# Weight loads of the attention stage: their grouping over semaphores and the waits on them

A Trainium2 kernel in raw Bass, reviewed for correctness before it was run.

## The reference

~~~python
import numpy as np
import jax
import jax.numpy as jnp
def _softmax(x, axis=-1):
    return jax.nn.softmax(x, axis=axis)
def _gelu(x):
    return jax.nn.gelu(x, approximate=True)
def _silu(x):
    return jax.nn.silu(x)
def _sigmoid(x):
    return jax.nn.sigmoid(x)
def _layernorm(x, axis=-1, eps=1e-05):
    m = jnp.mean(x, axis=axis, keepdims=True)
    v = jnp.var(x, axis=axis, keepdims=True)
    return (x - m) / jnp.sqrt(v + eps)
def _scatter_add(tgt, idx, src, axis=0):
    return tgt.at[idx].add(src)
def _segment_sum(src, seg, n):
    return jax.ops.segment_sum(src, seg, n)
kernel_name = 'mk_conv_seq_d2_conv_nchw192_r2_618e9b'
def setup_inputs(seed: int=0):
    np.random.seed(seed)
    _w = jnp.asarray
    def _rec_inputs():
        import jax
        import jax.numpy as jnp
        _gk = jax.random.key(seed)
        x = -0.0005963 + 1.001 * jax.random.normal(jax.random.fold_in(_gk, 1), (4, 96, 32, 32), jnp.float32)
        return x
    x = _rec_inputs()
    def _L0_conv_setup():
        import jax, jax.numpy as jnp
        import numpy as np
        D_MODEL = 96
        D_STATE = 16
        D_CONV = 4
        EXPAND = 2
        D_INNER = EXPAND * D_MODEL
        DT_RANK = (D_MODEL + 15) // 16
        B_SZ, H_IMG, W_IMG = (4, 32, 32)
        LN_EPS = 1e-05
        def _mamba(x, W_in, conv_w, conv_b, W_xproj, W_dt, b_dt, A_log, D, W_out):
            Bb, L, _ = x.shape
            xz = x @ W_in
            xr, z = jnp.split(xz, 2, axis=-1)
            xc = jnp.transpose(xr, (0, 2, 1))
            xc = jax.lax.conv_general_dilated(xc, conv_w[:, None, :], (1,), [(D_CONV - 1, 0)], dimension_numbers=('NCH', 'OIH', 'NCH'), feature_group_count=D_INNER)
            xr = jax.nn.silu(jnp.transpose(xc + conv_b[None, :, None], (0, 2, 1)))
            dbl = xr @ W_xproj
            dt = jax.nn.softplus(dbl[..., :DT_RANK] @ W_dt + b_dt)
            Bm = dbl[..., DT_RANK:DT_RANK + D_STATE]
            Cm = dbl[..., DT_RANK + D_STATE:]
            A = -jnp.exp(A_log)
            def step(h, inp):
                dt_t, B_t, C_t, x_t = inp
                h = jnp.exp(dt_t[:, :, None] * A) * h + (dt_t * x_t)[:, :, None] * B_t[:, None, :]
                y_t = jnp.einsum('ben,bn->be', h, C_t)
                return (h, y_t)
            h0 = jnp.zeros((Bb, D_INNER, D_STATE), x.dtype)
            xs = (dt.transpose(1, 0, 2), Bm.transpose(1, 0, 2), Cm.transpose(1, 0, 2), xr.transpose(1, 0, 2))
            _, ys = jax.lax.scan(step, h0, xs)
            y = ys.transpose(1, 0, 2) + xr * D
            y = y * jax.nn.silu(z)
            return y @ W_out
        key = jax.random.key(seed)
        ks = jax.random.split(key, 8)
        s = lambda k, shape, sc: jax.random.normal(k, shape, jnp.float32) * sc
        dt_bias = float(np.log(np.expm1(0.01)))
        return {'x': jax.random.normal(ks[0], (B_SZ, D_MODEL, H_IMG, W_IMG), jnp.float32), 'gamma': jnp.ones((D_MODEL,), jnp.float32), 'beta': jnp.zeros((D_MODEL,), jnp.float32), 'W_in': s(ks[1], (D_MODEL, 2 * D_INNER), 0.05), 'conv_w': s(ks[2], (D_INNER, D_CONV), 0.3), 'conv_b': jnp.zeros((D_INNER,), jnp.float32), 'W_xproj': s(ks[3], (D_INNER, DT_RANK + 2 * D_STATE), 0.05), 'W_dt': s(ks[4], (DT_RANK, D_INNER), 0.1), 'b_dt': jnp.full((D_INNER,), dt_bias, jnp.float32), 'A_log': jnp.log(jnp.tile(jnp.arange(1, D_STATE + 1, dtype=jnp.float32), (D_INNER, 1))), 'D': jnp.ones((D_INNER,), jnp.float32), 'W_out': s(ks[5], (D_INNER, D_MODEL), 0.05)}
    _L0_conv_all = _L0_conv_setup()
    _L0_conv_in = {k: v for k, v in _L0_conv_all.items() if k in ('gamma', 'beta', 'W_in', 'conv_w', 'conv_b', 'W_xproj', 'W_dt', 'b_dt', 'A_log', 'D', 'W_out')}
    del _L0_conv_all
    def _L1_conv_setup():
        import jax, jax.numpy as jnp
        import numpy as np
        DIM = 96
        HEADS = 6
        HD = DIM // HEADS
        WIN = 7
        K = WIN * WIN
        B, H, W = (4, 56, 56)
        EPS = 1e-05
        PAD = WIN // 2
        def _conv1x1(x, w, b):
            return jnp.einsum('bchw,oc->bohw', x, w) + b[None, :, None, None]
        key = jax.random.key(seed)
        ks = jax.random.split(key, 8)
        def n(k, shape, scale=0.02):
            return jax.random.normal(k, shape, dtype=jnp.float32) * scale
        return {'x': jax.random.normal(ks[0], (B, DIM, H, W), dtype=jnp.float32), 'bn_gamma': jnp.ones((DIM,), jnp.float32), 'bn_beta': jnp.zeros((DIM,), jnp.float32), 'qkv_w': n(ks[1], (3 * DIM, DIM)), 'qkv_b': jnp.zeros((3 * DIM,), jnp.float32), 'dm_w': n(ks[2], (K, 2 * HD, WIN, WIN)), 'dm_b': jnp.zeros((K,), jnp.float32), 'rel_bias': n(ks[3], (K, HEADS)), 'proj_w': n(ks[4], (DIM, DIM)), 'proj_b': jnp.zeros((DIM,), jnp.float32), 'c1_w': n(ks[5], (4 * DIM, DIM)), 'c1_b': jnp.zeros((4 * DIM,), jnp.float32), 'c2_w': n(ks[6], (DIM, 4 * DIM)), 'c2_b': jnp.zeros((DIM,), jnp.float32)}
    _L1_conv_all = _L1_conv_setup()
    _L1_conv_in = {k: v for k, v in _L1_conv_all.items() if k in ('bn_gamma', 'bn_beta', 'qkv_w', 'qkv_b', 'dm_w', 'dm_b', 'rel_bias', 'proj_w', 'proj_b', 'c1_w', 'c1_b', 'c2_w', 'c2_b')}
    del _L1_conv_all
    return {'x': x, 'L0_conv_gamma': _L0_conv_in['gamma'], 'L0_conv_beta': _L0_conv_in['beta'], 'L0_conv_W_in': _L0_conv_in['W_in'], 'L0_conv_conv_w': _L0_conv_in['conv_w'], 'L0_conv_conv_b': _L0_conv_in['conv_b'], 'L0_conv_W_xproj': _L0_conv_in['W_xproj'], 'L0_conv_W_dt': _L0_conv_in['W_dt'], 'L0_conv_b_dt': _L0_conv_in['b_dt'], 'L0_conv_A_log': _L0_conv_in['A_log'], 'L0_conv_D': _L0_conv_in['D'], 'L0_conv_W_out': _L0_conv_in['W_out'], 'L1_conv_bn_gamma': _L1_conv_in['bn_gamma'], 'L1_conv_bn_beta': _L1_conv_in['bn_beta'], 'L1_conv_qkv_w': _L1_conv_in['qkv_w'], 'L1_conv_qkv_b': _L1_conv_in['qkv_b'], 'L1_conv_dm_w': _L1_conv_in['dm_w'], 'L1_conv_dm_b': _L1_conv_in['dm_b'], 'L1_conv_rel_bias': _L1_conv_in['rel_bias'], 'L1_conv_proj_w': _L1_conv_in['proj_w'], 'L1_conv_proj_b': _L1_conv_in['proj_b'], 'L1_conv_c1_w': _L1_conv_in['c1_w'], 'L1_conv_c1_b': _L1_conv_in['c1_b'], 'L1_conv_c2_w': _L1_conv_in['c2_w'], 'L1_conv_c2_b': _L1_conv_in['c2_b']}
def reference(x, L0_conv_gamma, L0_conv_beta, L0_conv_W_in, L0_conv_conv_w, L0_conv_conv_b, L0_conv_W_xproj, L0_conv_W_dt, L0_conv_b_dt, L0_conv_A_log, L0_conv_D, L0_conv_W_out, L1_conv_bn_gamma, L1_conv_bn_beta, L1_conv_qkv_w, L1_conv_qkv_b, L1_conv_dm_w, L1_conv_dm_b, L1_conv_rel_bias, L1_conv_proj_w, L1_conv_proj_b, L1_conv_c1_w, L1_conv_c1_b, L1_conv_c2_w, L1_conv_c2_b):
    import jax
    import jax.numpy as jnp
    def _L0_conv_ref(x, gamma, beta, W_in, conv_w, conv_b, W_xproj, W_dt, b_dt, A_log, D, W_out):
        import jax, jax.numpy as jnp
        import numpy as np
        D_MODEL = 96
        D_STATE = 16
        D_CONV = 4
        EXPAND = 2
        D_INNER = EXPAND * D_MODEL
        DT_RANK = (D_MODEL + 15) // 16
        B_SZ, H_IMG, W_IMG = (4, 32, 32)
        LN_EPS = 1e-05
        def _mamba(x, W_in, conv_w, conv_b, W_xproj, W_dt, b_dt, A_log, D, W_out):
            Bb, L, _ = x.shape
            xz = x @ W_in
            xr, z = jnp.split(xz, 2, axis=-1)
            xc = jnp.transpose(xr, (0, 2, 1))
            xc = jax.lax.conv_general_dilated(xc, conv_w[:, None, :], (1,), [(D_CONV - 1, 0)], dimension_numbers=('NCH', 'OIH', 'NCH'), feature_group_count=D_INNER)
            xr = jax.nn.silu(jnp.transpose(xc + conv_b[None, :, None], (0, 2, 1)))
            dbl = xr @ W_xproj
            dt = jax.nn.softplus(dbl[..., :DT_RANK] @ W_dt + b_dt)
            Bm = dbl[..., DT_RANK:DT_RANK + D_STATE]
            Cm = dbl[..., DT_RANK + D_STATE:]
            A = -jnp.exp(A_log)
            def step(h, inp):
                dt_t, B_t, C_t, x_t = inp
                h = jnp.exp(dt_t[:, :, None] * A) * h + (dt_t * x_t)[:, :, None] * B_t[:, None, :]
                y_t = jnp.einsum('ben,bn->be', h, C_t)
                return (h, y_t)
            h0 = jnp.zeros((Bb, D_INNER, D_STATE), x.dtype)
            xs = (dt.transpose(1, 0, 2), Bm.transpose(1, 0, 2), Cm.transpose(1, 0, 2), xr.transpose(1, 0, 2))
            _, ys = jax.lax.scan(step, h0, xs)
            y = ys.transpose(1, 0, 2) + xr * D
            y = y * jax.nn.silu(z)
            return y @ W_out
        Bb, C, Hh, Ww = x.shape
        x_flat = x.reshape(Bb, C, Hh * Ww).transpose(0, 2, 1)
        mu = x_flat.mean(-1, keepdims=True)
        var = ((x_flat - mu) ** 2).mean(-1, keepdims=True)
        x_norm = (x_flat - mu) * jax.lax.rsqrt(var + LN_EPS) * gamma + beta
        x_in = jnp.concatenate([x_norm, x_norm[:, ::-1]], axis=0)
        out2 = _mamba(x_in, W_in, conv_w, conv_b, W_xproj, W_dt, b_dt, A_log, D, W_out)
        out_fwd, out_rev = (out2[:Bb], out2[Bb:, ::-1])
        out = (out_fwd + out_rev) * 0.5 + x_flat
        return out.transpose(0, 2, 1).reshape(Bb, C, Hh, Ww)
    def _L1_conv_ref(x, bn_gamma, bn_beta, qkv_w, qkv_b, dm_w, dm_b, rel_bias, proj_w, proj_b, c1_w, c1_b, c2_w, c2_b):
        import jax, jax.numpy as jnp
        import numpy as np
        DIM = 96
        HEADS = 6
        HD = DIM // HEADS
        WIN = 7
        K = WIN * WIN
        B, H, W = (4, 56, 56)
        EPS = 1e-05
        PAD = WIN // 2
        def _conv1x1(x, w, b):
            return jnp.einsum('bchw,oc->bohw', x, w) + b[None, :, None, None]
        Bx, C, Hx, Wx = x.shape
        shortcut = x
        mean = jnp.mean(x, axis=(0, 2, 3), keepdims=True)
        var = jnp.var(x, axis=(0, 2, 3), keepdims=True)
        xn = (x - mean) * jax.lax.rsqrt(var + EPS)
        xn = xn * bn_gamma[None, :, None, None] + bn_beta[None, :, None, None]
        qkv = _conv1x1(xn, qkv_w, qkv_b).reshape(Bx, 3, HEADS, HD, Hx, Wx)
        q, k, v = (qkv[:, 0], qkv[:, 1], qkv[:, 2])
        scale = HD ** (-0.5)
        qk = jnp.concatenate([(q * scale).reshape(Bx * HEADS, HD, Hx, Wx), k.reshape(Bx * HEADS, HD, Hx, Wx)], axis=1)
        attn = jax.lax.conv_general_dilated(qk, dm_w, (1, 1), [(PAD, PAD), (PAD, PAD)], dimension_numbers=('NCHW', 'OIHW', 'NCHW')) + dm_b[None, :, None, None]
        attn = attn.reshape(Bx, HEADS, K, Hx, Wx)
        attn = attn + rel_bias.T[None, :, :, None, None]
        attn = jax.nn.softmax(attn, axis=2)
        patches = jax.lax.conv_general_dilated_patches(v.reshape(Bx * HEADS, HD, Hx, Wx), (WIN, WIN), (1, 1), [(PAD, PAD), (PAD, PAD)], dimension_numbers=('NCHW', 'OIHW', 'NCHW'))
        patches = patches.reshape(Bx, HEADS, HD, K, Hx, Wx)
        out = jnp.einsum('bnckhw,bnkhw->bnchw', patches, attn).reshape(Bx, C, Hx, Wx)
        out = _conv1x1(out, proj_w, proj_b)
        x1 = shortcut + out
        h = _conv1x1(x1, c1_w, c1_b)
        h = jax.nn.gelu(h, approximate=False)
        h = _conv1x1(h, c2_w, c2_b)
        return x1 + h
    def _gn(v, G=32, eps=1e-05):
        B_, C_, H_, W_ = v.shape
        g = v.reshape(B_, G, C_ // G, H_, W_)
        m = jnp.mean(g, axis=(2, 3, 4), keepdims=True)
        s = jnp.var(g, axis=(2, 3, 4), keepdims=True)
        return ((g - m) / jnp.sqrt(s + eps)).reshape(v.shape)
    def _ln_c(v, eps=1e-06):
        m = jnp.mean(v, axis=1, keepdims=True)
        s = jnp.var(v, axis=1, keepdims=True)
        return (v - m) / jnp.sqrt(s + eps)
    def _ln_t(v, eps=1e-05):
        m = jnp.mean(v, axis=-1, keepdims=True)
        s = jnp.var(v, axis=-1, keepdims=True)
        return (v - m) / jnp.sqrt(s + eps)
    def _to_tokens(v):
        B_, C_, H_, W_ = v.shape
        return v.reshape(B_, C_, H_ * W_).transpose(0, 2, 1)
    def _from_tokens(t, like):
        B_, C_, H_, W_ = like.shape
        return t.transpose(0, 2, 1).reshape(B_, C_, H_, W_)
    x = _L0_conv_ref(x, L0_conv_gamma, L0_conv_beta, L0_conv_W_in, L0_conv_conv_w, L0_conv_conv_b, L0_conv_W_xproj, L0_conv_W_dt, L0_conv_b_dt, L0_conv_A_log, L0_conv_D, L0_conv_W_out)
    x = _L1_conv_ref(x, L1_conv_bn_gamma, L1_conv_bn_beta, L1_conv_qkv_w, L1_conv_qkv_b, L1_conv_dm_w, L1_conv_dm_b, L1_conv_rel_bias, L1_conv_proj_w, L1_conv_proj_b, L1_conv_c1_w, L1_conv_c1_b, L1_conv_c2_w, L1_conv_c2_b)
    return x
_drawn_inputs = setup_inputs
def setup_inputs(seed=0):
    import zlib
    import numpy as np
    out = dict(_drawn_inputs(seed))
    spreads = {'L0_conv_gamma': (1.0, 0.6),
     'L0_conv_beta': (0.0, 0.8),
     'L0_conv_conv_b': (0.0, 0.8),
     'L0_conv_b_dt': (-4.600165843963623, 0.6),
     'L0_conv_D': (1.0, 0.6),
     'L1_conv_bn_gamma': (1.0, 0.6),
     'L1_conv_bn_beta': (0.0, 0.8),
     'L1_conv_qkv_b': (0.0, 0.412),
     'L1_conv_dm_b': (0.0, 0.8),
     'L1_conv_proj_b': (0.0, 0.401),
     'L1_conv_c1_b': (0.0, 1.308),
     'L1_conv_c2_b': (0.0, 0.316)}
    factors = {'L0_conv_W_xproj': 8.0,
     'L0_conv_W_dt': 8.0,
     'L0_conv_A_log': 8.0,
     'L1_conv_qkv_w': 8.0,
     'L1_conv_dm_w': 8.0,
     'L1_conv_rel_bias': 41.604,
     'L1_conv_proj_w': 3.295}
    for name, (base, spread) in spreads.items():
        noise = np.random.default_rng([zlib.crc32(name.encode()), seed]).standard_normal(out[name].shape)
        drawn = base * np.exp(spread * noise) if base else spread * noise
        out[name] = jnp.asarray(drawn.astype(out[name].dtype))
    for name, factor in factors.items():
        out[name] = (out[name] * factor).astype(out[name].dtype)
    return out
~~~

## The kernel before

This version failed with a semaphore race:

~~~text
SemaphoreRace: DVE (I-7117) waits for semaphore $140 l1_loaded1 >= 112, which can be met by SP (I-5438) (incremented it to 64), SP (I-5439) (incremented it to 80), SP (I-5440) (incremented it to 96), SP (I-5441) (incremented it to 112) and also by SP (I-5457) (incremented it to 128), SP (I-5458) (incremented it to 144), SP (I-5459) (incremented it to 160), SP (I-5460) (incremented it to 176): on hardware the wait may pass after either.
~~~

Parts that the change does not touch are left out, as marked.

~~~python
from contextlib import ExitStack
import concourse.bass as bass
from concourse import mybir
import numpy as np
F32 = mybir.dt.float32
BF16 = mybir.dt.bfloat16
ALU = mybir.AluOpType
ACT = mybir.ActivationFunctionType
AX = mybir.AxisListType
B, C, H, W = 4, 96, 32, 32
L = H * W
HALF = L // 2
E_IN, N_ST, RANK, TAPS = 192, 16, 6, 4
PAD = TAPS - 1
E_LO, E_HI = 128, E_IN - 128
PAIR_ROWS = E_HI
LN_EPS = 1e-5
A_RING, H_RING, HC_RING, C_RING, SUM_LAG = 3, 3, 4, 4, 3
ROWS = 3 * 2 * N_ST + RANK
LOADS = [4, 7, 12, 8]
HEADS, HD, WIN = 6, 16, 7
K2 = WIN * WIN
R = WIN // 2
HP = H + 2 * R
V_ROW = HD * HP
IMAGES = B * HEADS
PAIRS = IMAGES // 2
TILES = IMAGES // 4
HH = HP // 2
X4_RING = 4
G_BANKS = 2
BN_EPS = 1e-5
BN_VAR, BN_DONE = 2 * B + 1, 2 * B + 7
L1_LOADS = [7, 13]
DVE_ROWS = (4, 4, 4, 4, 4, 4)
DVE_MLP = {(4, 0): ((0, 0),), (4, 1): ((0, 8),), (4, 2): ((1, 0),), (4, 3): ((1, 8),), (5, 2): ((2, 0),),
           (5, 3): ((2, 8),)}
EXP_AFTER = (1, 3, 6, 8, 10)
LAST_TILE = [(HEADS * b + HEADS - 1) // 4 for b in range(B)]
def scan_order(ap, direction):
    return ap if direction == 0 else ap[:, ::-1]
def cols(th, n=HALF):
    return slice(th * n, (th + 1) * n)
TILE_ORDER = [("L", 0, 0), ("L", 1, 0), ("H", 0, 0), ("L", 0, 1), ("L", 1, 1), ("H", 0, 1),
              ("L", 2, 0), ("H", 1, 0), ("L", 3, 0), ("L", 2, 1), ("H", 1, 1), ("L", 3, 1)]
N_TILES = len(TILE_ORDER)
UNITS = N_TILES * N_ST
XR_SLOT = (0, 1, 2, 3, 4, 5, 3, 6, 0, 4, 1, 5)
XR_TILES = 7
STEPS = {"conv": TAPS, "xp": 2}
FIRST = [("cen", 0), ("var", 0), ("cen", 1), ("var", 1), ("conv", 0), ("conv", 2), ("xp", 0, 0), ("dt", 0),
         ("conv", 1)]
PLAN = [
    (0, "xp", 1, 0, 0), (2, "xp", 1, 0, 1), (5, "dt", 1, 0), (6, "dt", 1, 1), (7, "conv", 3, 0), (11, "conv", 3, 1),
    (15, "conv", 5, 0), (19, "dt", 2, 0), (20, "dt", 2, 1), (20, "conv", 5, 1), (25, "xp", 0, 1, 0),
    (27, "xp", 0, 1, 1), (29, "conv", 4, 0), (33, "dt", 3, 0), (34, "dt", 3, 1), (35, "conv", 4, 1),
    (40, "xp", 1, 1, 0), (42, "xp", 1, 1, 1), (44, "z", 0, 0), (45, "z", 0, 1), (46, "cen", 2, 0), (47, "cen", 2, 1),
    (49, "var", 2, 0), (50, "var", 2, 1), (51, "dt", 4, 0), (52, "dt", 4, 1), (53, "cen", 3, 0), (54, "cen", 3, 1),
    (56, "var", 3, 0), (57, "var", 3, 1), (58, "conv", 6, 0), (62, "conv", 6, 1), (66, "dt", 5, 0), (67, "dt", 5, 1),
    (68, "conv", 7, 0), (72, "conv", 7, 1), (76, "z", 1, 0), (77, "z", 1, 1), (78, "out", 0, 0, 0),
    (79, "out", 0, 0, 1), (79, "xp", 2, 0, 0), (81, "xp", 2, 0, 1), (84, "dt", 6, 0), (85, "dt", 6, 1),
    (86, "z", 2, 0), (87, "z", 2, 1), (88, "conv", 8, 0), (92, "conv", 8, 1), (97, "xp", 3, 0, 0), (99, "xp", 3, 0, 1),
    (101, "dt", 7, 0), (102, "dt", 7, 1), (103, "out", 1, 1, 0), (104, "out", 1, 1, 1), (105, "out", 2, 0, 0),
    (106, "out", 2, 0, 1), (107, "out", 2, 1, 0), (108, "out", 2, 1, 1), (109, "conv", 9, 0), (113, "dt", 8, 0),
    (114, "dt", 8, 1), (115, "conv", 9, 1), (119, "conv", 10, 0), (123, "conv", 10, 1), (128, "xp", 2, 1, 0),
    (130, "xp", 2, 1, 1), (133, "dt", 9, 0), (134, "dt", 9, 1), (135, "conv", 11, 0), (139, "conv", 11, 1),
    (144, "xp", 3, 1, 0), (146, "xp", 3, 1, 1), (149, "dt", 10, 0), (150, "dt", 10, 1), (151, "z", 3, 0),
    (152, "z", 3, 1), (162, "dt", 11, 0), (163, "dt", 11, 1), (166, "z", 4, 0), (167, "z", 4, 1),
    (168, "out", 3, 2, 0), (169, "out", 3, 2, 1), (182, "z", 5, 0), (183, "z", 5, 1), (184, "out", 4, 2, 0),
    (185, "out", 4, 2, 1), (186, "out", 4, 3, 0), (187, "out", 4, 3, 1)]
LAST = [("out", 5, 3, 0), ("out", 5, 3, 1)]
JOBS = [f + (th,) for f in FIRST for th in range(2)] + [p[1:] for p in PLAN] + LAST
DONE_AT = {p[1:]: p[0] + STEPS.get(p[1], 1) for p in PLAN}
CONVS = [j[1] for j in JOBS if j[0] == "conv" and j[2] == 0]
SEQS = [j[1:3] for j in JOBS if j[0] == "xp" and j[3] == 0]
SKIP_AT = (42, 60, 75, 142, 158, 171)
def group_tiles(g):
    return 6 * (g // 3) + g % 3, 6 * (g // 3) + g % 3 + 3
# ... lines 79 to 87 left out
def mamba(nc, t, x1, c_d):
    with ExitStack() as ctx:
        def sb(name, shape, dt=F32):
            return ctx.enter_context(nc.sbuf_tensor(name, shape, dt))
        def ps(name, shape):
            return ctx.enter_context(nc.psum_tensor(name, shape, F32))
        def sem(name):
            return ctx.enter_context(nc.semaphore(name))
# ... lines 96 to 126 left out
        f_ps = ps("f_ps", [128, 2, HALF])
        loaded = [sem(f"loaded{i}") for i in range(4)]
        set_up = sem("set_up")
        a_exp = sem("a_exp")
# ... lines 131 to 162 left out
        def left(eng, n):
            same = [j for j in JOBS[:n] if (j[0] == "out") == (JOBS[n - 1][0] == "out")]
            eng.wait_ge(left_dve if JOBS[n - 1][0] == "out" else left_act, len(same))
        def xr_of(t):
            return xr[:, XR_SLOT[t], :]
# ... lines 168 to 170 left out
        def _(sp):
# ... lines 172 to 188 left out
            ]
            assert [len(g) for g in groups] == LOADS
            for group, done in zip(groups, loaded):
                for dst, src in group:
                    sp.dma_start(dst, src).then_inc(done, 16)
            for k in range(UNITS):
                tile, n = divmod(k, N_ST)
# ... lines 196 to 209 left out
        def c_loads(k):
            return sum(len(tile_seqs(i // N_ST)) for i in range(k % C_RING, k + 1, C_RING))
        @block.tensor
        def _(pe):
# ... lines 214 to 310 left out
            def sum_states(k):
# ... lines 312 to 328 left out
                mm.then_inc(summed, 1)
            pe.wait_ge(loaded[0], 16 * LOADS[0])
            for name, b in FIRST[0:4]:
                if name == "cen" and b == 1:
                    pe.wait_ge(loaded[1], 16 * LOADS[1])
                for th in range(2):
                    norm_job(name, b, th)
            pe.wait_ge(set_up, 3)
            for tile in (0, 2):
                for th in range(2):
                    for j in range(TAPS):
                        conv_job(tile, th, j)
            pe.wait_ge(loaded[2], 16 * LOADS[2])
            for th in range(2):
                for part in range(2):
# ... lines 344 to 350 left out
            spread_b(0)
            pe.wait_ge(loaded[3], 16 * LOADS[3])
            for k in range(UNITS):
                spread_b(k + 1)
# ... lines 355 to 362 left out
        def _(act):
            def leave(job, out, src, func=ACT.Identity, **kw):
                act.wait_ge(job_done, J(*job))
                nc.scalar.activation(out, src, func, **kw).then_inc(left_act, 1)
            def xi(b, s):
                return xn[:, b, PAD + s.start:PAD + s.stop]
# ... lines 369 to 478 left out
            def copy_y(k):
                tile, n = divmod(k - SUM_LAG, N_ST)
                if n == 0 and 0 < tile <= N_TILES and TILE_ORDER[tile - 1][2] == 0:
# ... lines 482 to 486 left out
                    nc.scalar.activation(y[:, g % 3, :], y_ps[:, :], ACT.Copy).then_inc(y_copied, 1)
            act.wait_ge(loaded[0], 16 * LOADS[0])
            act.wait_ge(set_up, 1)
            nc.scalar.preload_act_table_set("natural_log_exp_and_others")
# ... lines 491 to 499 left out
            affine(1)
            act.wait_ge(loaded[2], 16 * LOADS[2])
            nc.scalar.activation(a_neg[:, :, :], a_neg[:, :, :], ACT.Exp).then_inc(a_exp, 1)
            act.wait_ge(set_up, 3)
# ... lines 504 to 600 left out
        def _(dve):
# ... lines 602 to 642 left out
            nc.vector.memset(norm[:, 2:3], LN_EPS).then_inc(set_up, 1)
            dve.wait_ge(loaded[1], 16 * LOADS[1])
            for part in range(2):
                j = slice(2 * part, 2 * part + 2)
# ... lines 647 to 649 left out
            for b in range(2):
                scale_norm(nc.vector, dve, b)
            dve.wait_ge(loaded[2], 16 * LOADS[2])
            nc.vector.tensor_copy(pick[:, :, :], pick_f.unsqueeze(2).broadcast_to([ROWS - RANK, N_ST, 128]))\
                .then_inc(set_up, 1)
# ... lines 655 to 662 left out
            lowest(nc.vector, dve, 0)
            dve.wait_ge(loaded[3], 16 * LOADS[3])
            for k in range(UNITS):
                times_b(k)
# ... lines 667 to 669 left out
            for _, *job in LAST:
                add_out(*job)
            left(dve, len(JOBS))
def attention(nc, t, x1, scratch):
    scores_d, v_d, o_d, qk_d = scratch
    with ExitStack() as ctx:
        def sb(name, shape, dt=F32):
            return ctx.enter_context(nc.sbuf_tensor(name, shape, dt))
        def ps(name, shape):
            return ctx.enter_context(nc.psum_tensor(name, shape, F32))
        def sem(name):
            return ctx.enter_context(nc.semaphore(name))
        qkv_w = sb("qkv_w", [C, 3 * C])
        qkv_s = sb("qkv_s", [C, 3 * C])
        qkv_b = sb("qkv_b", [128, 3])
        qkv_bias = sb("qkv_bias", [128, 3])
        qkv_scale = sb("qkv_scale", [128, 3])
        bn = sb("bn", [C, 3])
        bn_stats = sb("bn_stats", [C, 2 * B, nc.vector.BN_STATS_DIM])
        bn_mv = sb("bn_mv", [C, nc.vector.BN_AGGR_DIM])
        bn_scale, bn_shift = sb("bn_scale", [C, 1]), sb("bn_shift", [C, 1])
        w_even = sb("w_even", [128, WIN, 64])
        w_odd = sb("w_odd", [128, WIN, 64])
        w_both = sb("w_both", [128, WIN, 64])
        eye = sb("eye", [128, 128])
        rel = sb("rel", [128, HEADS // 2])
        dm_b = sb("dm_b", [128, 1])
        proj_w, proj_b = sb("proj_w", [C, C]), sb("proj_b", [C, 1])
        c1_w, c1_b = sb("c1_w", [C, 4 * C]), sb("c1_b", [128, 3])
        c2_w, c2_b = sb("c2_w", [128, 3, C]), sb("c2_b", [C, 1])
        qk = sb("qk", [128, 2, 4, HH, HP])
        v = sb("v", [C, 2, H, HP])
        x4 = sb("x4", [128, X4_RING, 3, H // 2, HP])
        sc = sb("sc", [128, 2, 3, HALF])
        at = sb("at", [128, 2, K2, W])
        den = sb("den", [128, 2, W])
        vw = sb("vw", [128, 2, WIN, HD, HP])
        prod_v = sb("prod_v", [128, WIN, HD, W])
        prod_p = sb("prod_p", [128, WIN, HD, W])
        zeros = prod_p[0:IMAGES].rearrange("p k c x -> p (k c x)")[:, 0:R * V_ROW]
        acc_p = sb("acc_p", [128, HD, W])
        o_t = sb("o_t", [128, HD, W])
        o = sb("o", [C, L])
        up = sb("up", [128, 3, L])
        sc_ps = ps("sc_ps", [128, 2, HALF])
        e_ps = ps("e_ps", [128, 2 * HALF])
        acc_ps = ps("acc_ps", [128, 2 * HALF])
        g_ps = ps("g_ps", [128, G_BANKS, HALF])
        mx = e_ps[:, 2 * HALF - W:]
        acc_v = acc_ps.rearrange("p (k c x) -> p k c x", k=2, x=W)
        loaded = [sem(f"l1_loaded{i}") for i in range(2)]
        padded = sem("padded")
        zeroed = sem("zeroed")
        bn_step = sem("bn_step")
        rel_ready = sem("rel_ready")
        w_ready = sem("w_ready")
        job_done = sem("g_done")
        left_act = sem("left_act")
        left_dve = sem("left_dve")
        differed = sem("differed")
        odd_stored = [sem(f"odd_stored{m}") for m in range(2)]
        dif_stored = [sem(f"dif_stored{m}") for m in range(2)]
        odd_in = [sem(f"odd_in{i}") for i in range(2)]
        dif_in = [sem(f"dif_in{i}") for i in range(2)]
        scored = sem("scored")
        sc_out = sem("sc_out")
        sc_stored = [sem(f"sc_stored{i}") for i in range(2)]
        sides = sem("sides")
        v_stored = [sem(f"v_stored{b}") for b in range(B)]
        at_in = [sem(f"at_in{i}") for i in range(2)]
        vw_in = [sem(f"vw_in{i}") for i in range(2)]
        soft = sem("soft")
        less = sem("less")
        exped = sem("exped")
        e_copied = sem("e_copied")
        pv = sem("pv")
        pp = sem("pp")
        normed = sem("normed")
        o_stored = sem("o_stored")
        o_in = sem("o_in")
        out_s = sem("out_stored")
        block = ctx.enter_context(nc.Block())
        def pv_before(j):
            return sum(5 * n + 2 for n in DVE_ROWS[:j])
        def row_start(j, r):
            return pv_before(j) + 5 * r
        def pp_before(j):
            return sum(5 * (WIN - n) - 1 for n in DVE_ROWS[:j])
        def e_rows(lo, hi):
            return e_ps[:, WIN * W * lo:WIN * W * hi].rearrange("p (k x) -> p k x", x=W)
        def job_list():
            seq = [("bias", 0), ("qkv", 0, 0), ("qkv", 0, 1), ("bias", 1), ("qkv", 0, 2), ("qkv", 0, 3), ("bias", 2),
                   ("qkv", 0, 4), ("qkv", 0, 5)]
            seq += [("qkv", b, i) for b in range(1, B) for i in range(6)]
            seq += [("mlp", b, i) for b in range(B) for i in range(10)]
            return {name: n + 1 for n, name in enumerate(seq)}
        JOB = job_list()
        def by_dve(name):
            return name[0] == "bias" or name[0] == "mlp" and name[2] not in range(2, 8)
        def left(eng, name):
            mine = [n for n in JOB if by_dve(n) == by_dve(name)]
            eng.wait_ge(left_dve if by_dve(name) else left_act, mine.index(name) + 1)
        def load_odd(eng, image):
            b, hd = divmod(image, HEADS)
            p, slot = image // 2, image % X4_RING
            eng.wait_ge(odd_stored[hd // 4], 16 * (b + 1))
            src = qk_d[image, 0, 0]
            eng.dma_start(x4[:, slot, 0, :, :].rearrange("p y x -> p (y x)"),
                          bass.AP(src.tensor, src.offset, [[HP, 4], [3 * HH * HP, 2 * HD], [1, H // 2 * HP]]))\
                .then_inc(odd_in[p % 2], 16)
        def load_dif(eng, image):
            b, hd = divmod(image, HEADS)
            p, slot = image // 2, image % X4_RING
            eng.wait_ge(dif_stored[hd // 4], 16 * (b + 1))
            for plane, taps in ((1, 4), (2, 3)):
                src = qk_d[image, 0, plane]
                eng.dma_start(x4[0:32 * taps, slot, plane, :, :].rearrange("p y x -> p (y x)"),
                              bass.AP(src.tensor, src.offset, [[HP, taps], [3 * HH * HP, 2 * HD], [1, H // 2 * HP]]))\
                    .then_inc(dif_in[p % 2], 16)
        @block.sync
        def _(sp):
            first = [(qkv_w[:, :], t["qkv_w"]), (qkv_b[:, 0:1], t["qkv_b"][0:128]),
                     (qkv_b[0:64, 1:2], t["qkv_b"][128:192]), (qkv_b[0:C, 2:3], t["qkv_b"][192:288]),
                     (qkv_scale[:, :], t["qkv_scale"]), (bn[:, 0:1], t["bn_gamma"]), (bn[:, 1:2], t["bn_beta"])]
            second = [(w_even[:, :, 0:K2], t["dm_w"][0:128]), (w_odd[0:96, :, 0:K2], t["dm_w"][128:224]),
                      (eye[:, :], t["ident"])]
            for i in range(2):
                rows = slice(64 * i, 64 * i + K2)
                second += [(rel[rows, :], t["rel_bias"][:, i::2]), (dm_b[rows, :], t["dm_b"])]
            third = [(proj_w[:, :], t["proj_w"]), (proj_b[:, :], t["proj_b"]), (c1_w[:, :], t["c1_w"]),
                     (c1_b[:, :], t["c1_b"]), (c2_w[:, :, :], t["c2_w"]), (c2_b[:, :], t["c2_b"])]
            assert [len(first), len(second) + len(third)] == L1_LOADS
            def store_odd(b, m):
                heads = (4, 2)[m]
                left(sp, ("qkv", b, 2 * m + 1))
                sp.dma_start(qk_d[HEADS * b + 4 * m:HEADS * b + 4 * m + heads, :, 0].rearrange("i c n -> (i c) n"),
                             qk[0:32 * heads, m, 0, :, :].rearrange("p y x -> p (y x)"))\
                    .then_inc(odd_stored[m], 16)
            def store_dif(b, m):
                heads = (4, 2)[m]
                sp.wait_ge(differed, 2 * (2 * b + m) + 2)
                sp.dma_start(qk_d[HEADS * b + 4 * m:HEADS * b + 4 * m + heads, :, 1:].rearrange("i c s n -> (i c) s n"),
                             qk[0:32 * heads, m, 2:4, :, :].rearrange("p s y x -> p s (y x)"))\
                    .then_inc(dif_stored[m], 16)
            def store_v(b):
                left(sp, ("qkv", b, 5))
                for hd in range(HEADS):
                    sp.dma_start(v_d[HEADS * b + hd, R:R + H].rearrange("y c x -> c y x"),
                                 v[HD * hd:HD * hd + HD, b % 2, :, :]).then_inc(v_stored[b], 16)
            def load_tile(j):
                if j >= 2:
                    sp.wait_ge(pv, pv_before(j - 1))
                    sp.wait_ge(pp, pp_before(j - 1))
                for i in range(2):
                    sp.wait_ge(sc_stored[i], 32 * (j + 1))
                for i in range(4):
                    src = scores_d[4 * j + i]
                    for e in range(2):
                        sp.dma_start(at[32 * i + 16 * e:32 * i + 16 * e + 16, j % 2, :, :],
                                     src[:, e].rearrange("k (r x) -> r k x", x=W)).then_inc(at_in[j % 2], 16)
                sp.wait_ge(sides, 32)
                for b in range(4 * j // HEADS, (4 * j + 3) // HEADS + 1):
                    sp.wait_ge(v_stored[b], 16 * HEADS)
                for i in range(4):
                    src = v_d[4 * j + i]
                    win = bass.AP(src.tensor, src.offset, [[V_ROW, 2], [2 * V_ROW, H // 2], [1, WIN * V_ROW]])
                    sp.dma_start(vw[32 * i:32 * i + 32, j % 2].rearrange("p r c x -> p (r c x)"), win)\
                        .then_inc(vw_in[j % 2], 16)
            def store_o(j):
                sp.wait_ge(normed, j + 1)
                for i in range(4):
                    for e in range(2):
                        sp.dma_start(o_d[4 * j + i].rearrange("c (r e x) -> e r c x", e=2, x=W)[e],
                                     o_t[32 * i + 16 * e:32 * i + 16 * e + 16, :, :]).then_inc(o_stored, 16)
            def load_o(b):
                sp.wait_ge(o_stored, 128 * (LAST_TILE[b] + 1))
                if b:
                    sp.wait_ge(job_done, JOB["mlp", b - 1, 1])
                sp.dma_start(o[:, :], o_d[HEADS * b:HEADS * (b + 1)].rearrange("i c n -> (i c) n")).then_inc(o_in, 16)
            with nc.allow_non_contiguous_dma(reason="small weights"):
                for dst, src in first:
                    sp.dma_start(dst, src).then_inc(loaded[0], 16)
                sp.wait_ge(padded, 1)
                for dst, src in second:
                    sp.dma_start(dst, src).then_inc(loaded[1], 16)
            sp.wait_ge(zeroed, 1)
            store_odd(0, 0)
            load_odd(sp, 0)
            store_dif(0, 0)
            load_odd(sp, 2)
            load_dif(sp, 0)
            load_dif(sp, 2)
            with nc.allow_non_contiguous_dma(reason="small weights"):
                for dst, src in third:
                    sp.dma_start(dst, src).then_inc(loaded[1], 16)
            store_odd(0, 1)
            store_dif(0, 1)
            sp.wait_ge(zeroed, 3)
            for side in (0, R + H):
                sp.dma_start(v_d[:, side:side + R].rearrange("i r c x -> i (r c x)"), zeros).then_inc(sides, 16)
            store_v(0)
            for b in range(1, B):
                for m in range(2):
                    store_odd(b, m)
                    store_dif(b, m)
                store_v(b)
                if b < 3:
                    load_tile(b - 1)
            for j in range(TILES):
                store_o(j)
                if j in LAST_TILE:
                    load_o(LAST_TILE.index(j))
                if j + 2 < TILES:
                    load_tile(j + 2)
            for b in range(B):
                for th in range(2):
                    left(sp, ("mlp", b, 8 + th))
                    sp.dma_start(t["out"][b][:, cols(th)], x1[:, b, cols(th)]).then_inc(out_s, 16)
            sp.wait_ge(out_s, 32 * B)
            sp.wait_ge(o_stored, 32 * IMAGES)
        @block.tensor
        def _(pe):
            def free(job):
                if job > G_BANKS:
                    left(pe, list(JOB)[job - G_BANKS - 1])
            def bank(job):
                return g_ps[:, job % G_BANKS, :]
            def bias(m):
                n = JOB["bias", m]
                free(n)
                w = (slice(0, 128), slice(128, 192), slice(192, 288))[m]
                pe.matmul(bank(n)[0:w.stop - w.start, 0:1], qkv_w[:, w], bn_shift[:, :], start=True,
                          stop=True).then_inc(job_done, 1)
            def qkv(b, i):
                n = JOB["qkv", b, i]
                free(n)
                m, th = i // 2, i % 2
                w = (slice(0, 128), slice(128, 192), slice(192, 288))[m]
                pe.matmul(bank(n)[0:w.stop - w.start, :], qkv_s[:, w], x1[:, b, cols(th)], start=True,
                          stop=True).then_inc(job_done, 1)
            def score(p):
                both, even, odd = 3 * p, 3 * p + 1, 3 * p + 2
                for n, w, rows, plane in ((both, w_both, 128, 0), (even, w_even, 128, 1), (odd, w_odd, 96, 2)):
                    if n == both:
                        pe.wait_ge(odd_in[p % 2], 32 * (p // 2 + 1))
                    if n == even:
                        pe.wait_ge(dif_in[p % 2], 64 * (p // 2 + 1))
                    if n >= 2:
                        pe.wait_ge(sc_out, n - 1)
                    for dx in range(WIN):
                        for i in range(2):
                            mm = pe.matmul(sc_ps[64 * i:64 * i + 64, n % 2, :], w[0:rows, dx, :],
                                           x4[0:rows, (2 * p + i) % X4_RING, plane, :, dx:dx + W],
                                           start=(dx == 0), stop=(n == both and dx == WIN - 1))
                    if n != both:
                        pe.wait_ge(sc_out, both + 1)
                        mm = pe.matmul(sc_ps[:, n % 2, :], eye[:, :], sc[:, p % 2, 2, :], start=False, stop=True)
                    mm.then_inc(scored, 1)
            def mlp(b, i):
                n = JOB["mlp", b, i]
                free(n)
                if i < 2:
                    if i == 0:
                        pe.wait_ge(o_in, 16 * (b + 1))
                    pe.matmul(bank(n)[0:C, :], proj_w[:, :], o[:, cols(i)], start=True, stop=True)\
                        .then_inc(job_done, 1)
                elif i < 8:
                    m, th = (i - 2) % 3, (i - 2) // 3
                    left(pe, ("mlp", b, th))
                    pe.matmul(bank(n)[:, :], c1_w[:, 128 * m:128 * m + 128], x1[:, b, cols(th)], start=True,
                              stop=True).then_inc(job_done, 1)
                else:
                    th = i - 8
                    left(pe, ("mlp", b, 4 + 3 * th))
                    for m in range(3):
                        mm = pe.matmul(bank(n)[0:C, :], c2_w[:, m, :], up[:, m, cols(th)], start=(m == 0),
                                       stop=(m == 2))
                    mm.then_inc(job_done, 1)
            pe.wait_ge(loaded[0], 16 * L1_LOADS[0])
            pe.wait_ge(bn_step, BN_DONE)
            for m in range(3):
                bias(m)
                for i in range(2):
                    qkv(0, 2 * m + i)
            pe.wait_ge(loaded[1], 16 * 7)
            pe.wait_ge(w_ready, 1)
            for p in range(PAIRS):
                score(p)
                if p + 1 < B:
                    for i in range(6):
                        qkv(p + 1, i)
            pe.wait_ge(loaded[1], 16 * L1_LOADS[1])
            for b in range(B):
                for i in range(10):
                    mlp(b, i)
        @block.scalar
        def _(act):
            def qkv(b, i):
                n = JOB["qkv", b, i]
                m, th = i // 2, i % 2
                act.wait_ge(job_done, n)
                rows = (128, 64, C)[m]
                src = g_ps[0:rows, n % G_BANKS, :]
                if m < 2:
                    if b and th == 0:
                        act.wait_ge(odd_stored[m], 16 * b)
                        act.wait_ge(differed, 2 * (2 * b - 2 + m) + 2)
                    at0 = qk[0:rows, m, 0, 8 * th + 1, R:R + W]
                    dst = bass.AP(at0.tensor, at0.offset, [list(at0.ap[0]), [HH * HP + HP, 2], [HP, 8], [1, W]])
                    src = src.rearrange("p (t u x) -> p u t x", u=2, x=W)
                else:
                    if b >= 2 and th == 0:
                        act.wait_ge(v_stored[b - 2], 16 * HEADS)
                    dst = v[:, b % 2, 16 * th:16 * th + 16, R:R + W]
                    src = src.rearrange("p (y x) -> p y x", x=W)
                nc.scalar.activation(dst, src, ACT.Identity, bias=qkv_bias[0:rows, m:m + 1],
                                     scale=qkv_scale[0:rows, m:m + 1]).then_inc(left_act, 1)
            def store_scores(p):
                if p == 0:
                    act.wait_ge(rel_ready, 1)
                for q, plane in enumerate((2, 0, 1)):
                    act.wait_ge(scored, 3 * p + q + 1)
                    if p >= 2 and q == 0:
                        act.wait_ge(sc_stored[p % 2], 32 * (p // 2))
                    if q == 0:
                        nc.scalar.activation(sc[:, p % 2, plane, :], sc_ps[:, (3 * p + q) % 2, :], ACT.Identity,
                                             bias=rel[:, p % 3:p % 3 + 1]).then_inc(sc_out, 1)
                    else:
                        nc.scalar.activation(sc[:, p % 2, plane, :], sc_ps[:, (3 * p + q) % 2, :], ACT.Copy)\
                            .then_inc(sc_out, 1)
                act.wait_ge(sc_out, 3 * p + 3)
                for i in range(2):
                    act.dma_start(scores_d[2 * p + i], sc[64 * i:64 * i + K2, p % 2, 0:2, :])\
                        .then_inc(sc_stored[p % 2], 16)
            def load_x4(p):
                for i in range(2):
# ... lines 1006 to 1056 left out
        def _(pool):
            def fold(base, first):
                for n, (lo, hi) in enumerate((((0, 3), (4, 7)), ((0, 2), (2, 4)))):
                    pool.wait_ge(pp, base + n)
                    nc.gpsimd.tensor_tensor(prod_p[:, lo[0]:lo[1]], prod_p[:, lo[0]:lo[1]], prod_p[:, hi[0]:hi[1]],
                                            ALU.add).then_inc(pp, 1)
                pool.wait_ge(pp, base + 2)
                if first:
                    nc.gpsimd.tensor_tensor(acc_p[:, :, :], prod_p[:, 0], prod_p[:, 1], ALU.add).then_inc(pp, 1)
                    return
# ... lines 1067 to 1086 left out
        def _(dve):
# ... lines 1088 to 1097 left out
            nc.vector.reciprocal(bn_scale[:, :], bn_scale[:, :]).then_inc(bn_step, 1)
            dve.wait_ge(loaded[0], 16 * L1_LOADS[0])
            dve.wait_ge(bn_step, BN_VAR + 2)
            nc.vector.tensor_tensor(bn_scale[:, :], bn_scale[:, :], bn[:, 0:1], ALU.mult).then_inc(bn_step, 1)
# ... lines 1102 to 1146 left out
                    product(nc.vector, j, dy, 2, WIN, e, prod_v[:, 2:]).then_inc(pv, 1)
                    n = 2
                else:
                    product(nc.vector, j, dy, 0, WIN, e, prod_v[:, :, :, :]).then_inc(pv, 1)
                    n = 1
                for k in range(2 * n - 2, WIN - 1, 2):
                    dve.wait_ge(pv, base + n)
                    nc.vector.tensor_tensor(acc_v, acc_v, prod_v[:, k:k + 2], ALU.add).then_inc(pv, 1)
                    n += 1
                dve.wait_ge(pv, base + n)
                nc.vector.tensor_tensor(acc_v[:, 0], acc_v[:, 0], prod_v[:, WIN - 1], ALU.add).then_inc(pv, 1)
            def tile(j):
                dve.wait_ge(exped, j + 1)
                nc.vector.tensor_reduce(den[:, 0, :], at[:, j % 2].rearrange("p k x -> p x k"), AX.X, ALU.add)\
                    .then_inc(soft, 1)
                dve.wait_ge(soft, 3 * j + 2)
                nc.vector.reciprocal(den[:, 1, :], den[:, 0, :]).then_inc(soft, 1)
                dve.wait_ge(vw_in[j % 2], 64 * (j // 2 + 1))
                dve.wait_ge(e_copied, j + 1)
                for dy in range(DVE_ROWS[j]):
                    if dy == DVE_ROWS[j] - 1 and j + 1 < TILES:
                        maximum(j + 1)
                    for m, i in DVE_MLP.get((j, dy), ()):
                        mlp_out(m, i)
                        mlp_out(m, i + 1)
                    row(j, dy)
                base = row_start(j, DVE_ROWS[j])
                dve.wait_ge(pv, base)
                dve.wait_ge(pp, pp_before(j + 1))
                nc.vector.tensor_tensor(acc_p[:, :, :], acc_p[:, :, :], acc_v[:, 1], ALU.add).then_inc(pv, 1)
                dve.wait_ge(pv, base + 1)
                nc.vector.tensor_tensor(acc_v[:, 0], acc_v[:, 0], acc_p[:, :, :], ALU.add).then_inc(pv, 1)
                dve.wait_ge(pv, base + 2)
                dve.wait_ge(soft, 3 * j + 3)
                if j:
                    dve.wait_ge(o_stored, 128 * j)
                nc.vector.tensor_tensor(o_t[:, :, :], acc_v[:, 0],
                                        den[:, 1, :].unsqueeze(1).broadcast_to([128, HD, W]),
                                        ALU.mult).then_inc(normed, 1)
            bias(0)
            dve.wait_ge(zeroed, 1)
            differences(0, 0)
            bias(1)
            bias(2)
            dve.wait_ge(loaded[1], 16 * 7)
            nc.vector.tensor_tensor(w_both[:, :, :], w_even[:, :, :], w_odd[:, :, :], ALU.add).then_inc(w_ready, 1)
            nc.vector.tensor_scalar(rel[:, :], rel[:, :], dm_b[:, 0:1], None, ALU.add).then_inc(rel_ready, 1)
            differences(0, 1)
            for b in range(1, B - 1):
                for m in range(2):
                    differences(b, m)
            maximum(0)
            for m in range(2):
                differences(B - 1, m)
            for j in range(TILES):
                tile(j)
            for i in (0, 1, 8, 9):
                mlp_out(B - 1, i)
def program(nc, t):
    scratch = (nc.dram_tensor("scores_d", (IMAGES, K2, 2, HALF), F32, kind="Internal").ap(),
               nc.dram_tensor("v_d", (IMAGES, HP, HD, HP), F32, kind="Internal").ap(),
               nc.dram_tensor("o_d", (IMAGES, HD, L), F32, kind="Internal").ap(),
               nc.dram_tensor("qk_d", (IMAGES, 2 * HD, 3, HH * HP), F32, kind="Internal").ap())
    with nc.sbuf_tensor("x1", [C, B, L], F32) as x1:
        mamba(nc, t, x1, nc.dram_tensor("c_d", (2 * B, N_ST, L), F32, kind="Internal").ap())
        attention(nc, t, x1, scratch)
def constants():
    center = np.stack([np.eye(C) - 1.0 / C, np.full((C, C), 1.0 / C)], 1)
    q_scale = np.ones((128, 3))
    q_scale[:, 0:2] = np.tile(np.repeat([HD ** -0.5, 1.0], HD), 4)[:, None]
    return {"center": center, "ident": np.eye(128), "pick": np.tile(np.eye(2 * N_ST, N_ST), (3, 1)),
            "qkv_scale": q_scale}
def kernel(**inputs):
    import concourse.bacc as _bacc
    from concourse.bass_utils import run_bass_kernel_spmd as _run
    g = {k.replace("L0_conv_", "").replace("L1_conv_", ""): np.asarray(v) for k, v in inputs.items()}
    def col(v):
        return v.reshape(-1, 1)
    order = [s * C + hd * HD + c for hd in range(HEADS) for s in range(2) for c in range(HD)] + \
        list(range(2 * C, 3 * C))
    xp_order = 3 * list(range(RANK, RANK + 2 * N_ST)) + list(range(RANK))
    arrays = {
        "x": g["x"].reshape(B, C, L), "gamma": col(g["gamma"]), "beta": col(g["beta"]), "W_in": g["W_in"],
        "conv_w": g["conv_w"].T.reshape(1, TAPS * E_IN), "conv_b": col(g["conv_b"]), "W_xproj": g["W_xproj"][:, xp_order],
        "W_dt": g["W_dt"], "b_dt": col(g["b_dt"]), "D": col(g["D"]), "W_out": g["W_out"],
        "A_log": g["A_log"],
        "bn_gamma": col(g["bn_gamma"]), "bn_beta": col(g["bn_beta"]),
        "qkv_w": g["qkv_w"][order].T, "qkv_b": col(g["qkv_b"][order]),
        "dm_w": g["dm_w"].transpose(2, 1, 3, 0)[[0, 2, 4, 6, 1, 3, 5]].reshape(WIN * 2 * HD, WIN, K2), "dm_b": col(g["dm_b"]),
# ... lines 1236 to 1242 left out
    for name, v in arrays.items():
        v = np.ascontiguousarray(v)
        feed[f"in_{name}"] = v
        t[name] = nc.dram_tensor(f"in_{name}", v.shape, F32, kind="ExternalInput").ap()
    t["out"] = nc.dram_tensor("out_x", (B, C, L), F32, kind="ExternalOutput").ap()
# ... lines 1248 to 1251 left out
~~~

## The change

The attention stage loads its small weights in three groups from the SP queue. The third group (projection and MLP weights) is issued late, so that the first score operands do not queue behind it. Each group now has its own semaphore, and `L1_LOADS = [7, 7, 6]` gives each count. The score path waits for all of group two, the MLP path waits for all of group three, and no wait stops at part of a semaphore's total.

~~~diff
--- before.py
+++ after.py
@@ -30,9 +30,9 @@
 X4_RING = 4
 G_BANKS = 2
 BN_EPS = 1e-5
 BN_VAR, BN_DONE = 2 * B + 1, 2 * B + 7
-L1_LOADS = [7, 13]
+L1_LOADS = [7, 7, 6]
 DVE_ROWS = (4, 4, 4, 4, 4, 4)
 DVE_MLP = {(4, 0): ((0, 0),), (4, 1): ((0, 8),), (4, 2): ((1, 0),), (4, 3): ((1, 8),), (5, 2): ((2, 0),),
            (5, 3): ((2, 8),)}
 EXP_AFTER = (1, 3, 6, 8, 10)
@@ -716,9 +716,9 @@
         acc_ps = ps("acc_ps", [128, 2 * HALF])
         g_ps = ps("g_ps", [128, G_BANKS, HALF])
         mx = e_ps[:, 2 * HALF - W:]
         acc_v = acc_ps.rearrange("p (k c x) -> p k c x", k=2, x=W)
-        loaded = [sem(f"l1_loaded{i}") for i in range(2)]
+        loaded = [sem(f"l1_loaded{i}") for i in range(3)]
         padded = sem("padded")
         zeroed = sem("zeroed")
         bn_step = sem("bn_step")
         rel_ready = sem("rel_ready")
@@ -797,9 +797,9 @@
                 rows = slice(64 * i, 64 * i + K2)
                 second += [(rel[rows, :], t["rel_bias"][:, i::2]), (dm_b[rows, :], t["dm_b"])]
             third = [(proj_w[:, :], t["proj_w"]), (proj_b[:, :], t["proj_b"]), (c1_w[:, :], t["c1_w"]),
                      (c1_b[:, :], t["c1_b"]), (c2_w[:, :, :], t["c2_w"]), (c2_b[:, :], t["c2_b"])]
-            assert [len(first), len(second) + len(third)] == L1_LOADS
+            assert [len(first), len(second), len(third)] == L1_LOADS
             def store_odd(b, m):
                 heads = (4, 2)[m]
                 left(sp, ("qkv", b, 2 * m + 1))
                 sp.dma_start(qk_d[HEADS * b + 4 * m:HEADS * b + 4 * m + heads, :, 0].rearrange("i c n -> (i c) n"),
@@ -860,9 +860,9 @@
             load_dif(sp, 0)
             load_dif(sp, 2)
             with nc.allow_non_contiguous_dma(reason="small weights"):
                 for dst, src in third:
-                    sp.dma_start(dst, src).then_inc(loaded[1], 16)
+                    sp.dma_start(dst, src).then_inc(loaded[2], 16)
             store_odd(0, 1)
             store_dif(0, 1)
             sp.wait_ge(zeroed, 3)
             for side in (0, R + H):
@@ -950,16 +950,16 @@
             for m in range(3):
                 bias(m)
                 for i in range(2):
                     qkv(0, 2 * m + i)
-            pe.wait_ge(loaded[1], 16 * 7)
+            pe.wait_ge(loaded[1], 16 * L1_LOADS[1])
             pe.wait_ge(w_ready, 1)
             for p in range(PAIRS):
                 score(p)
                 if p + 1 < B:
                     for i in range(6):
                         qkv(p + 1, i)
-            pe.wait_ge(loaded[1], 16 * L1_LOADS[1])
+            pe.wait_ge(loaded[2], 16 * L1_LOADS[2])
             for b in range(B):
                 for i in range(10):
                     mlp(b, i)
         @block.scalar
@@ -1187,9 +1187,9 @@
             dve.wait_ge(zeroed, 1)
             differences(0, 0)
             bias(1)
             bias(2)
-            dve.wait_ge(loaded[1], 16 * 7)
+            dve.wait_ge(loaded[1], 16 * L1_LOADS[1])
             nc.vector.tensor_tensor(w_both[:, :, :], w_even[:, :, :], w_odd[:, :, :], ALU.add).then_inc(w_ready, 1)
             nc.vector.tensor_scalar(rel[:, :], rel[:, :], dm_b[:, 0:1], None, ALU.add).then_inc(rel_ready, 1)
             differences(0, 1)
             for b in range(1, B - 1):
~~~

## The check

The check is the build for the chip, then a run in the instruction-level simulator with its race detector on. The run must end, and the outputs must be finite and agree with the reference within bounds. The ways it can end:

A. it passes
B. a data race: two accesses to the same memory (SBUF, PSUM or DRAM) that nothing orders, a PSUM bank conflict among them
C. a semaphore race: a wait that different increments can meet, or an increment or clear that is not ordered with a wait and can change what the wait sees
D. deadlock or hang: instructions wait on each other for ever, whether the build finds the cycle, the simulator stops, or the run times out
E. NaN or inf turns up in an output or on the way
F. wrong values: finite, but they differ from the reference by more than the check allows
G. a read of memory that was never written or still holds another tile's data, or an access out of bounds
H. the build refuses the kernel: no space, an operand or instruction that the hardware rules do not allow, or a check of the builder such as low-precision accumulation
I. the chip stops the program with an error

## The review, before the run

**The changed semaphores.**
- The Trainium skill's page "DMA: Bandwidth & Descriptors" says a DMA's 16 arrives as separate +1 writes from up to 16 engines. A wait for part of the DMAs in flight therefore proves nothing, which was the old fault.
- `first` has 7 entries, `second` 3 + 2·2 = 7 and `third` 6. The assert matches.
- `loaded[1]` ends at 112, and PE and DVE both wait for 112. `loaded[2]` ends at 96, and PE waits for 96. Every visible wait now asks for the whole total.
- ACT and DVE readers of `c1_b`, `c2_b` and `proj_b` are ordered through PE's wait and `job_done`.

**Other DMA semaphores, checked safe.**
- `odd_stored[m]`: `store_odd(b, m)` follows an ACT evacuation that waited for `16 * b`, which includes the store of the previous image, so increments never overlap.
- `sc_stored`: ACT waits `32 * (p // 2)` before reusing `sc`. SP's `32 * (j + 1)` matches pairs 2j and 2j+1.
- `at_in`, `vw_in`: tile j is loaded only after `pv_before(j - 1)` and `pp_before(j - 1)`, so tile j-2 has consumed its wait.
- `o_stored`: DVE waits `128 * j` before `normed` lets `store_o(j)` start. The final count is 128·6 = 32·24.
- `o_in`: each load follows `JOB["mlp", b - 1, 1]`.
- `sides`, `v_stored[b]` and `out_s` are awaited at full totals.

**Buffers and banks.**
- `g_ps` has two banks, guarded by `free`.
- The order of `left_dve` matches `DVE_MLP`: (0,0), (0,1), (0,8), (0,9), (1,0) and so on.
- `sc_ps` bank n%2 is guarded by `sc_out >= n - 1`.
- The two images of a pair start on different PSUM quadrants, so their `start` flags do not collide.
- `zeros` aliases `prod_p`, but `vw` loads follow `sides >= 32`, so Pool's first product is ordered behind the zero stores.

**Early waits.** SP's first stores, `differences(0, 0)`, the biases and the first x4 loads form no cycle. `maximum(0)` sits before `differences(B - 1, m)`, so an exponential after pair 1 can proceed.

**Least trusted place: SP's tile loop against ACT's order.** The earlier run stopped before reaching it.
- `LAST_TILE` is [1, 2, 4, 5]. At j = 2, SP runs `store_o(2)`, then `load_o(1)`, then `load_tile(4)`.
- `load_o(1)` contains `sp.wait_ge(job_done, JOB["mlp", b - 1, 1])`, which is job 29.
- PE issues no `mlp` job until all twelve `score(p)` calls are done.
- `score(11)` has both = 33 and needs `sc_out >= 34` before its first identity matmul. That is ACT's first evacuation of pair 11.
- `EXP_AFTER = (1, 3, 6, 8, 10)` has five entries. They fit tiles 0 to 4, whose last pairs are 1, 3, 5, 7 and 9.
- Read plainly, ACT runs the exponential of tile 4 after pair 10 and before pair 11. That needs `maximum(4)`, which needs tile 4 in `at`, so it needs `load_tile(4)`.

The resulting cycle is: SP in `load_o(1)` waits for PE; PE in `score(11)` waits for ACT; ACT in the exponential of tile 4 waits for DVE; DVE in `maximum(4)` waits for SP.

The ACT main loop is not shown. If it places that exponential after pair 11, the cycle vanishes. No visible line does so, and the early position of `maximum(0)` suits the plain reading.

**Numerics and build.** The attention stage's operands are fp32, the arithmetic is untouched, and the earlier version already built.

Chances: A 0.37, B 0.05, C 0.07, D 0.41, E 0.01, F 0.05, G 0.02, H 0.01, I 0.01.

Forecast: D

## The result

The version deadlocked.

~~~text
DeadlockException: Deadlock detected!
simulate(): machine quiescent with 41 timeline(s) still parked — deadlock:
  core 0 I-5622: parked on SemWait { wait: SyncWait { sync_type: semaphore, id: 147, ant_name: Some("g_done"), wait_mode: sem_ge_imm, wait_value: Some(29), wait_reg: None }, receive_overhead_ns: 0 }
  core 0 I-6361: parked on DeviceAcquire { device: Engine { engine: PE, component: WAIT_STAGE }, role: OTHER, parts: DeviceParts { mask: 65535, mode: 0 } }
  core 0 I-6361: parked on SemWait { wait: SyncWait { sync_type: semaphore, id: 160, ant_name: Some("sc_out"), wait_mode: sem_ge_imm, wait_value: Some(34), wait_reg: None }, receive_overhead_ns: 29 }
  core 0 I-6363: parked on DeviceAcquire { device: Engine { engine: PE, component: WAIT_STAGE }, role: OTHER, parts: DeviceParts { mask: 65535, mode: 0 } }
  core 0 I-6364: parked on DeviceAcquire { device: Engine { engine: PE, component: WAIT_STAGE }, role: OTHER, parts: DeviceParts { mask: 65535, mode: 0 } }
  core 0 I-6365: parked on DeviceAcquire { device: Engine { engine: PE, component: WAIT_STAGE }, role: OTHER, parts: DeviceParts { mask: 65535, mode: 0 } }
  core 0 I-6366: parked on DeviceAcquire { device: Engine { engine: PE, component: WAIT_STAGE }, role: OTHER, parts: DeviceParts { mask: 65535, mode: 0 } }
  core 0 I-6367: parked on DeviceAcquire { device: Engine { engine: PE, component: WAIT_STAGE }, role: OTHER, parts: DeviceParts { mask: 65535, mode: 0 } }
  core 0 I-6368: parked on DeviceAcquire { device: Engine { engine: PE, component: WAIT_STAGE }, role: OTHER, parts: DeviceParts { mask: 65535, mode: 0 } }
  core 0 I-6369: parked on DeviceAcquire { device: Engine { engine: PE, component: WAIT_STAGE }, role: OTHER, parts: DeviceParts { mask: 65535, mode: 0 } }
  core 0 I-6370: parked on DeviceAcquire { device: Engine { engine: PE, component: ISSUE_QUEUE }, role: OTHER, parts: DeviceParts { mask: 65535, mode: 0 } }
  core 0 I-6822: parked on SemWait { wait: SyncWait { sync_type: semaphore, id: 173, ant_name: Some("less"), wait_mode: sem_ge_imm, wait_value: Some(5), wait_reg: None }, receive_overhead_ns: 8 }
  core 0 I-6824: parked on DeviceAcquire { device: Engine { engine: Activation, component: WAIT_STAGE }, role: OTHER, parts: DeviceParts { mask: 65535, mode: 0 } }
  core 0 I-7019: parked on SemWait { wait: SyncWait { sync_type: semaphore, id: 174, ant_name: Some("exped"), wait_mode: sem_ge_imm, wait_value: Some(5), wait_reg: None }, receive_overhead_ns: 8 }
[cut]
~~~

## The repair

A later version passed the same check. Against the failing version:

~~~diff
--- before.py
+++ after.py
@@ -30,18 +30,19 @@
 X4_RING = 4
 G_BANKS = 2
 BN_EPS = 1e-5
 BN_VAR, BN_DONE = 2 * B + 1, 2 * B + 7
 L1_LOADS = [7, 7, 6]
 DVE_ROWS = (4, 4, 4, 4, 4, 4)
 DVE_MLP = {(4, 0): ((0, 0),), (4, 1): ((0, 8),), (4, 2): ((1, 0),), (4, 3): ((1, 8),), (5, 2): ((2, 0),),
            (5, 3): ((2, 8),)}
 EXP_AFTER = (1, 3, 6, 8, 10)
+LOAD_O = (1, 3, 4, 5)
 LAST_TILE = [(HEADS * b + HEADS - 1) // 4 for b in range(B)]
 def scan_order(ap, direction):
     return ap if direction == 0 else ap[:, ::-1]
 def cols(th, n=HALF):
     return slice(th * n, (th + 1) * n)
 TILE_ORDER = [("L", 0, 0), ("L", 1, 0), ("H", 0, 0), ("L", 0, 1), ("L", 1, 1), ("H", 0, 1),
               ("L", 2, 0), ("H", 1, 0), ("L", 3, 0), ("L", 2, 1), ("H", 1, 1), ("L", 3, 1)]
 N_TILES = len(TILE_ORDER)
 UNITS = N_TILES * N_ST
@@ -871,22 +872,22 @@
             for b in range(1, B):
                 for m in range(2):
                     store_odd(b, m)
                     store_dif(b, m)
                 store_v(b)
                 if b < 3:
                     load_tile(b - 1)
             for j in range(TILES):
                 store_o(j)
-                if j in LAST_TILE:
-                    load_o(LAST_TILE.index(j))
                 if j + 2 < TILES:
                     load_tile(j + 2)
+                if j in LOAD_O:
+                    load_o(LOAD_O.index(j))
             for b in range(B):
                 for th in range(2):
                     left(sp, ("mlp", b, 8 + th))
                     sp.dma_start(t["out"][b][:, cols(th)], x1[:, b, cols(th)]).then_inc(out_s, 16)
             sp.wait_ge(out_s, 32 * B)
             sp.wait_ge(o_stored, 32 * IMAGES)
         @block.tensor
         def _(pe):
             def free(job):
@@ -1039,19 +1040,19 @@
                 store_scores(p)
                 if p + 2 < PAIRS:
                     load_x4(p + 2)
                 if p + 1 < B:
                     for i in range(6):
                         qkv(p + 1, i)
                 if p in EXP_AFTER:
                     exps(EXP_AFTER.index(p))
             for b in range(B):
-                if b == B - 1:
+                if b == 2:
                     exps(TILES - 1)
                 mlp(b)
         def product(engine, j, dy, lo, hi, e, prod):
             win = vw[:, j % 2, dy]
             shifted = bass.AP(win.tensor, win.offset + lo, [list(win.ap[0]), [1, hi - lo], [HP, HD], [1, W]])
             return engine.tensor_tensor(prod, shifted, e[:, lo:hi].unsqueeze(2).broadcast_to([128, hi - lo, HD, W]),
                                         ALU.mult)
         @block.gpsimd
         def _(pool):
~~~

## Which parts matter

Each of these was run through the same check:

- only the part of the repair at lines 39 to 39 (from `LAST_TILE = [(HEADS * b + HEADS - 1) // 4 for b in range(B)]`) of the failing version: deadlocked, as before
- only the part of the repair at lines 1048 to 1048 (from `if b == B - 1:`) of the failing version: deadlocked, as before
- the repair without its part at lines 880 to 884 (from `if j in LAST_TILE:`) of the failing version: deadlocked, as before
- the repair without its part at lines 1048 to 1048 (from `if b == B - 1:`) of the failing version: deadlocked, as before

## Why

**The first cycle.** It runs through four engines, each in its own code order.

- **SP.** `LAST_TILE` works out to [1, 2, 4, 5]. In the trip j = 2 of `for j in range(TILES):`, the order is `store_o(2)`, `load_o(1)`, `load_tile(4)`. `load_o(1)` holds `sp.wait_ge(job_done, JOB["mlp", b - 1, 1])`. There are 3 bias jobs and 24 qkv jobs, so `("mlp", 0, 1)` is job 29. The message shows `g_done` awaited at 29. `load_tile(4)` stands behind that wait.
- **PE.** All twelve `score(p)` calls precede the first `mlp`. In `score(11)`, `both` is 33, and `pe.wait_ge(sc_out, both + 1)` asks for 34. The message shows `sc_out` awaited at 34, so job 29 lies behind it.
- **ACT.** The context of the repair shows `store_scores(p)` ahead of `exps(EXP_AFTER.index(p))` in each trip. Pair 10 is entry 4, so `exps(4)` precedes `store_scores(11)`, which would raise `sc_out` to 34. ACT waits for `less` at 5.
- **DVE.** `maximum(4)` is called in the last row of `tile(3)`. It needs tile 4 in `at`, which `load_tile(4)` brings.

So SP waits for PE, PE for ACT, ACT for DVE, and DVE for a load that SP has not reached. The wait for `exped` at 5 is a consequence: `exps(4)` never ends.

**A second cycle behind it.** ACT runs `exps(TILES - 1)`, the exponential of tile 5, under `if b == B - 1:`, after `mlp(2)`.

- ACT's part of `mlp(2)` drains jobs `("mlp", 2, 2)` to `("mlp", 2, 7)`.
- PE issues `("mlp", 2, 2)` only after `left(pe, ("mlp", b, th))`, which needs DVE to have drained `("mlp", 2, 0)`.
- `DVE_MLP` puts that drain at (5, 2), inside `tile(5)`, behind `dve.wait_ge(exped, j + 1)` with the value 6.
- That needs `exps(5)`, which ACT reaches only after `mlp(2)`.

**What the repair does.**

- The part at lines 880 to 884 puts `load_tile(j + 2)` ahead of `load_o`, and `LOAD_O` moves `load_o(1)` from trip 2 to trip 3. `load_tile(4)` no longer stands behind job 29, so the first cycle is gone.
- `if b == 2:` puts `exps(5)` ahead of `mlp(2)`. Its maximum is taken in the last row of `tile(4)`, before `tile(5)`, so the second cycle is gone.
- Line 39 only defines the tuple. Alone it deadlocked.

The runs agree. The part at line 1048 alone deadlocked, the repair without lines 880 to 884 deadlocked, and the repair without line 1048 deadlocked. Both moves are needed. They cure the order of the work; no wait is weakened.

**The reviewed change.** Splitting the weight loads over three semaphores has no part in either cycle, and the repair keeps it. The same SP order stood in the version before, which stopped earlier on the semaphore race.

**Not settled.**

- The messages of the partial runs are not printed. That the repair without line 1048 stops in the second cycle is read from the code.
- Swapping the two statements while keeping `LAST_TILE` was not run, so whether the later trip for `load_o(1)` is needed is open.
- DVE's own entry does not appear before the cut, and the bodies of `maximum` and of ACT's `exps` and `mlp` are left out, so which instruction raises `less` is inferred.
- I-7019 is numbered below I-7117, DVE's early weight wait in the previous run. It may therefore belong to Pool.

## On a chip

The kernel would hang on a chip too, since the cycle is made of real semaphore waits in per-engine program order. The Trainium skill's page "Debugging Trainium Hangs" names an unsatisfiable set of semaphore waits as a cause of hangs, and such a run ends in an execute timeout. No run on a chip is shown.

## The review in hindsight

The review forecast D and named the first cycle exactly. The deciding step was writing down SP's trip j = 2 as `store_o(2)`, `load_o(1)`, `load_tile(4)` and asking which job `load_o(1)` awaits. Its numbers, job 29 and `sc_out >= 34`, are the ones in the message. It also read `EXP_AFTER` rightly as placing tile 4's exponential between pairs 10 and 11.

One thread was dropped. It said the five entries "fit tiles 0 to 4" and did not ask where tile 5's exponential must come. ACT's line for it is left out, so the second cycle could not be concluded. The constraint was visible, though: `DVE_MLP` drains `("mlp", 2, 0)` inside `tile(5)`, behind the wait for `exped` at 6. So that exponential had to precede ACT's part of `mlp(2)`. Checking only that "The order of `left_dve` matches `DVE_MLP`" did not reach this.

## What to carry to other kernels

When a fix clears a fault that stopped the run early, review the code behind it as if it had never run: here the next failure lay in lines the fix did not touch. For hand-ordered queues, write each engine's order near the end of a phase, and for each wait ask what stands behind it in the same queue. A prefetch placed after a store or load that waits for a later phase is a prime suspect. One removed cycle may leave another, so trace the last trip of each loop as well.
